# A change to a kernel

A Trainium2 kernel in raw Bass. Each change is traced through the code before it is run; then its result is given, and at the end why.

## The inputs

The reference program's inputs, by name, type and shape:

~~~text
x: float32 [16, 512, 512]
ctx_1024: float32 [16, 512, 512]
g_xattn: float32 [1]
g_ffn: float32 [1]
L0_ffn_w1: float32 [2048, 512]
L0_ffn_b1: float32 [2048]
L0_ffn_w2: float32 [512, 2048]
L0_ffn_b2: float32 [512]
~~~

## The kernel

This version passes the check below. Parts that the changes do not touch are left out, as marked.

~~~python
from contextlib import ExitStack
import concourse.bass as bass
from concourse import mybir
ALU = mybir.AluOpType
ACT = mybir.ActivationFunctionType
F32 = mybir.dt.float32
F32R = mybir.dt.float32r
F16 = mybir.dt.float16
F8 = mybir.dt.float8e4
P = 128
HEADS = 16
LOCAL = 128
NEG = -1e9
EPS = 1e-5
SLOTS = 64
BLK = 4
DC = 4
GRP = 4
JOBS = 2 * GRP
BIG = 3.0e38
ROWS = 3 * (512 // HEADS)
ST_LAG = 10
PV_LAG = 16
FFN_AT = 10
STACK_SLOTS = {1: 7, 2: 23, 3: 39, 0: 55}
OUT_SLOTS = {0: 31, 1: 47, 2: 63, 3: 15}
RSTD2_SLOT = 18
NORM_SLOTS = {0: 32, 1: 48, 2: 0, 3: 16}
XT_SLOTS = {0: 19, 1: 20, 2: 21, 3: 23}
NORM2_SLOTS = {0: 18, 1: 19, 2: 20, 3: 21}
STATS1_SLOTS = {0: 42, 1: 43, 2: 47, 3: 49}
Q_SLOTS = {0: 45, 1: 46, 2: 50, 3: 51}
Q_HI_SLOTS = {0: 47, 1: 48, 2: 51, 3: 52}
Q_LO_SLOTS = {0: 49, 1: 50, 2: 52, 3: 53}
K_SLOTS = {0: 47, 1: 48, 2: 49, 3: 50}
def window(qb):
    lo, hi = max(0, qb - 1), min(BLK - 1, qb + 1)
    return lo, hi - lo + 1, (lo - qb + 1) * P
def bank_jobs():
    jobs = []
    for g, slots in STACK_SLOTS.items():
        for j in range(JOBS):
            jobs.append((slots + j, 1, "stack", 1 if g == 0 else 0, g * JOBS + j))
    for g, n in OUT_SLOTS.items():
        jobs.append((n, 1, "out", -1 if g == 3 else 0, g))
    for tb in (0, 2):
        jobs.append((XT_SLOTS[tb], 1, "xt", -1, tb))
    for u in range(SLOTS // GRP):
        n = GRP * u + GRP + 1
        jobs.append((n % SLOTS, 0, "nmax", -(n // SLOTS), u))
    return sorted(jobs)
def flamingo_block(nc, x, ctx_in, g_xattn, g_ffn, w1, b1, w2, b2, out):
    NB, N, D = x.shape
    F = w1.shape[0]
    FT = F // P
    DH = D // HEADS
    SCALE = float(DH) ** -0.5
    assert N == BLK * P and D == DC * P and HEADS * BLK == SLOTS and FT * 3 + 16 == SLOTS
    def exists(s, rel):
        return 0 <= s + rel < NB
    with ExitStack() as stack:
        def sb(name, shape, dt):
            return stack.enter_context(nc.sbuf_tensor(name, shape, dt))
        def sem(name):
            return stack.enter_context(nc.semaphore(name))
        ctx_sb = [sb(f"ctx_sb{i}", [P, BLK, D], F32) for i in range(2)]
        x1 = [sb(f"x1_{i}", [P, BLK, D], F32) for i in range(2)]
        xr = sb("xr", [P, 2, D], F32)
        norm = sb("norm", [P, 2, D], F32)
        q_split = sb("q_split", [P, BLK, HEADS, 3, DH], F16)
        k_split = sb("k_split", [P, BLK, HEADS, 3, DH], F16)
        q_stack = sb("q_stack", [P, 2, GRP, N], F16)
        k_stack = sb("k_stack", [P, 2, GRP, N], F16)
        w1_hi = sb("w1_hi", [P, DC, F], F32R)
        w1_lo = sb("w1_lo", [P, DC, F], F32R)
        w2_q = sb("w2_q", [P, FT, D], F8)
# ... lines 77 to 83 left out
        attn = sb("attn", [P, BLK, P], F32)
# ... lines 85 to 88 left out
        ident16 = sb("ident16", [P, P], F16)
# ... lines 90 to 94 left out
        sums = sb("sums", [P, BLK, HEADS], F32)
        rsum = sb("rsum", [P, BLK, GRP], F32)
        stats1 = sb("stats1", [P, BLK, 6], F32)
        aggr1 = sb("aggr1", [P, BLK, 2], F32)
# ... lines 99 to 105 left out
        s_bank = [stack.enter_context(nc.psum_tensor(f"s_bank{i}", [P, 512], F32)) for i in range(2)]
        t_bank = [stack.enter_context(nc.psum_tensor(f"t_bank{i}", [P, 512], F32)) for i in range(2)]
        f_bank = [stack.enter_context(nc.psum_tensor(f"f_bank{i}", [P, 512], F32)) for i in range(2)]
        o_bank = stack.enter_context(nc.psum_tensor("o_bank", [P, 512], F32))
        m_bank = stack.enter_context(nc.psum_tensor("m_bank", [P, 512], F32))
        consts_ready = sem("consts_ready")
        picks_ready = sem("picks_ready")
# ... lines 113 to 119 left out
        ctx_landed = sem("ctx_landed")
        x1_landed = [sem(f"x1_landed{i}") for i in range(BLK)]
        xr_landed = [sem(f"xr_landed{i}") for i in range(2)]
        stored = [sem(f"stored{i}") for i in range(2)]
        scores_done = sem("scores_done")
        nmaxT_done = sem("nmaxT_done")
        st_done = sem("st_done")
        pv_done = sem("pv_done")
        stack_done = sem("stack_done")
        outT_done = sem("outT_done")
# ... lines 130 to 134 left out
        nmax_rows = sem("nmax_rows")
        stacked = sem("stacked")
        out_copied = sem("out_copied")
        rsum_done = sem("rsum_done")
        attn_done = sem("attn_done")
        x1_done = sem("x1_done")
        stats1_done, aggr1_done, veps1_done = sem("stats1_done"), sem("aggr1_done"), sem("veps1_done")
# ... lines 142 to 148 left out
        exp_done = sem("exp_done")
# ... lines 150 to 158 left out
        jobs = bank_jobs()
        w_pieces = FT + D // P * (F // 512)
        assert w_pieces == SLOTS // 2
        x_rows = x.rearrange("b (t p) d -> b t p d", p=P)
# ... lines 163 to 166 left out
        def shifted(n, lag):
            return (0, n - lag) if n >= lag else (-1, n - lag + SLOTS)
        def pairs():
            found = []
            for u in range(BLK * HEADS // GRP):
                kb = u % BLK
                lo, width, _ = window(kb)
                if kb > 0:
                    found.append((u, 0, True))
                if kb < BLK - 1:
                    found.append((u, (width - 1) * P, False))
            return found
        selects = pairs()
        def last_select(u):
            return sum(1 for v, _, _ in selects if v <= u)
        def xt_bank(tb):
            return m_bank if tb % 2 == 0 else f_bank[tb // 2 ^ 1]
        def pipeline(eng, body):
            for it in range(-1, 4):
                body(it, it)
            with eng.Fori(4, NB - 2, 2) as i:
                body(4, i)
                body(5, i + 1)
            for it in range(NB - 2, NB + 2):
                body(it, it)
        block = stack.enter_context(nc.Block())
        @block.sync
        def _(sp):
            for i, src in enumerate((g_xattn, g_ffn)):
                sp.dma_start(gates[:, i:i + 1], src.rearrange("(a n) -> a n", a=1).broadcast_to([P, 1])).then_inc(small_in, 16)
            sp.dma_start(b1_sb[:], b1.rearrange("(t p) -> p t", p=P), allow_slow_non_contiguous=True).then_inc(small_in, 16)
            sp.dma_start(norm[:, 1, :], b2.rearrange("(a n) -> a n", a=1).broadcast_to([P, D])).then_inc(small_in, 16)
            def body(s, e):
                if exists(s, 1):
                    if exists(s, -1):
                        sp.wait_ge(pv_done, e * 16)
                        sp.wait_ge(k_hi_done, (e + 1) * BLK)
                    sp.dma_start(ctx_sb[(s + 1) % 2][:], ctx_rows[e + 1]).then_inc(ctx_landed, 16)
                for tb in range(BLK):
                    if exists(s, -2):
                        sp.wait_ge(y_done, (e - 2) * BLK + tb + 1)
                        sp.dma_start(out_rows[e - 2, tb], y[:, tb % 2, :]).then_inc(stored[tb % 2], 16)
                    if exists(s, 0):
                        sp.dma_start(x1[s % 2][:, tb, :], x_rows[e, tb]).then_inc(x1_landed[tb], 16)
                if exists(s, 1):
                    for tb in range(BLK):
                        if tb >= 2:
                            sp.wait_ge(q_done, (e + 1) * BLK + tb - 1)
                        elif exists(s, 0):
                            sp.wait_ge(q_done, e * BLK + tb + 3)
                        sp.dma_start(xr[:, tb % 2, :], x_rows[e + 1, tb]).then_inc(xr_landed[tb % 2], 16)
            pipeline(nc.sync, body)
            for q in stored:
                sp.wait_ge(q, 16 * 2 * NB)
        @block.gpsimd
        def _(pool):
            nc.gpsimd.memset(ident[:], 0.0).then_inc(consts_ready, 1)
            nc.gpsimd.memset(ident16[:], 0.0).then_inc(consts_ready, 1)
            nc.gpsimd.memset(mask[:], 0.0).then_inc(consts_ready, 1)
            nc.gpsimd.memset(mhalf[:], -0.5).then_inc(consts_ready, 1)
            pool.wait_ge(consts_ready, 4)
            for t in (ident, ident16):
                nc.gpsimd.affine_select(out=t[:], in_=t[:], compare_op=ALU.not_equal, fill=1.0, base=0,
                                        pattern=[[-1, P]], channel_multiplier=1).then_inc(consts_ready, 1)
            nc.gpsimd.affine_select(out=mask[:], in_=mask[:], compare_op=ALU.is_ge, fill=NEG / SCALE, base=0,
                                    pattern=[[1, 3 * P]], channel_multiplier=-1).then_inc(consts_ready, 1)
            pool.wait_ge(consts_ready, 7)
            nc.gpsimd.affine_select(out=mask[:], in_=mask[:], compare_op=ALU.is_ge, fill=NEG / SCALE, base=2 * LOCAL,
                                    pattern=[[-1, 3 * P]], channel_multiplier=1).then_inc(consts_ready, 1)
            nc.gpsimd.memset(nmax[:], 0.0).then_inc(picks_ready, 1)
            pool.wait_ge(consts_ready, 8)
            pool.wait_ge(picks_ready, 1)
            nc.gpsimd.memset(k_stack[ROWS:P], 0.0).then_inc(picks_ready, 1)
            pool.wait_ge(picks_ready, 2)
            for part in range(2):
                for buf in range(2):
                    nc.gpsimd.affine_select(out=k_stack[ROWS:P, buf], in_=k_stack[ROWS:P, buf],
                                            compare_op=ALU.not_equal, fill=1.0, base=-GRP * part,
                                            pattern=[[-1, GRP], [0, N]], channel_multiplier=1).then_inc(picks_ready, 1)
                pool.wait_ge(picks_ready, 4 + 2 * part)
            def body(s, e):
                for n in range(SLOTS):
                    r, m = shifted(n, ST_LAG + GRP)
                    if m % GRP == 0 and exists(s, r):
                        u = m // GRP
                        pool.wait_ge(expt_done, (e + r) * SLOTS + m + GRP)
                        pool.sem_inc(waited["pool"], 1)
                        for v, col, before in selects:
                            if v == u:
                                block = probs_t[:, u % 2, :, col:col + P]
                                nc.gpsimd.affine_select(out=block, in_=block, compare_op=ALU.is_ge, fill=0.0, base=0,
                                                        pattern=[[0, GRP], [1 if before else -1, P]],
                                                        channel_multiplier=-1 if before else 1).then_inc(sel_done, 1)
                    if n == RSTD2_SLOT and exists(s, -1):
                        pool.wait_ge(veps2_done, e)
                        nc.gpsimd.tensor_tensor(rstd2[:], veps2[:], mhalf[:], ALU.pow).then_inc(rstd2_done, 1)
                    if exists(s, 1):
                        for tb in range(BLK):
                            if n == STATS1_SLOTS[tb]:
                                pool.wait_ge(veps1_done, (e + 1) * BLK + tb + 1)
                                nc.gpsimd.tensor_tensor(rstd1[:, tb:tb + 1], veps1[:, tb:tb + 1], mhalf[:, tb:tb + 1],
                                                        ALU.pow).then_inc(rstd1_done, 1)
                            if n == K_SLOTS[tb]:
                                pool.wait_ge(k_hi_done, (e + 1) * BLK + tb + 1)
                                nc.gpsimd.tensor_tensor(k_split[:, tb, :, 2, :],
                                                        ctx_sb[(s + 1) % 2][:, tb, :].rearrange("p (h d) -> p h d", h=HEADS),
                                                        k_split[:, tb, :, 0, :], ALU.subtract).then_inc(k_lo_done, 1)
            pipeline(nc.gpsimd, body)
        @block.scalar
        def _(act):
            def load_weights(k):
                t, c = divmod(k - FT, F // 512)
                src = w1_rows[k] if k < FT else w2_rows[t, c]
                act.dma_start(y[:, k % 2, :], src).then_inc(w_in[k % 2], 16)
# ... lines 281 to 284 left out
            def body(s, e):
                for n in range(SLOTS):
                    if exists(s, -1) and n - 1 in XT_SLOTS.values():
                        tb = [k for k in XT_SLOTS if XT_SLOTS[k] == n - 1][0]
                        act.wait_ge(xT_done, (e - 1) * BLK + tb + 1)
                        if tb == 0 and exists(s, -2):
                            act.wait_ge(ffn1_done, (e - 1) * FT)
                        nc.scalar.activation(xt_hi[:, :, tb * P:(tb + 1) * P],
                                             xt_bank(tb)[:].rearrange("p (c t) -> p c t", c=DC),
                                             ACT.Copy).then_inc(xt_hi_done, 1)
                    r, m = shifted(n, FFN_AT + 3)
                    if m >= 16 and (m - 16) % 3 == 0 and exists(s, r - 1):
                        f = (m - 16) // 3
                        act.wait_ge(ffn1_done, (e + r - 1) * FT + f + 1)
                        act.sem_inc(waited["act"], 1)
                        nc.scalar.activation(hq[:, f, :], f_bank[f % 2][:], ACT.Relu, bias=b1_sb[:, f:f + 1],
                                             saturate=False).then_inc(hq_done, 1)
                    r, m = shifted(n, ST_LAG + 1)
                    if exists(s, r):
                        u, width = m // GRP, window(m // GRP % BLK)[1]
                        act.wait_ge(st_done, (e + r) * SLOTS + m + 1)
                        if u >= 2 and m % GRP == 0:
                            act.wait_ge(pv_done, (e + r) * 16 + u - 1)
                        elif m % GRP == 0 and exists(s, r - 1):
                            act.wait_ge(pv_done, (e + r - 1) * 16 + 15 + u)
                        nc.scalar.activation(probs_t[:, u % 2, m % GRP, 0:width * P], t_bank[m % 2][:, 0:width * P],
                                             ACT.Exp, scale=SCALE).then_inc(expt_done, 1)
                    if exists(s, 0):
                        g, qb, h = n // 16, n // GRP % BLK, n // 16 * GRP + n % GRP
                        width = window(qb)[1]
                        act.wait_ge(max_done, e * SLOTS + n + 1)
                        scaled = masked[:, n % 2, 0:width * P]
                        nc.scalar.activation(scaled, scaled, ACT.Exp, bias=nbias[:, n:n + 1], scale=-1.0,
                                             accum_out=sums[:, qb, h:h + 1]).then_inc(exp_done, 1)
                    if exists(s, 1) and n in K_SLOTS.values():
                        tb = [k for k in K_SLOTS if K_SLOTS[k] == n][0]
                        if tb == 0:
                            act.wait_ge(ctx_landed, (e + 2) * 16)
                            if exists(s, 0):
                                act.wait_ge(stack_done, (e + 1) * BLK * JOBS)
                        nc.scalar.activation(k_split[:, tb, :, 0, :],
                                             ctx_sb[(s + 1) % 2][:, tb, :].rearrange("p (h d) -> p h d", h=HEADS),
                                             ACT.Copy).then_inc(k_hi_done, 1)
                    if exists(s, 1) and n in Q_HI_SLOTS.values():
                        tb = [k for k in Q_HI_SLOTS if Q_HI_SLOTS[k] == n][0]
                        act.wait_ge(q_done, (e + 1) * BLK + tb + 1)
                        nc.scalar.activation(q_split[:, tb, :, 0, :],
                                             norm[:, tb % 2, :].rearrange("p (h d) -> p h d", h=HEADS), ACT.Copy).then_inc(q_hi_done, 1)
                    if s == 0 and n % 2 == 1:
                        k = n // 2
                        act.wait_ge(w_t, k + 1)
                        if k + 2 < w_pieces:
                            load_weights(k + 2)
                        src = f_bank[k % 2][:].rearrange("p (c t) -> p c t", c=4)
                        if k < FT:
                            nc.scalar.activation(w1_hi[:, :, k * P:(k + 1) * P], src, ACT.Copy).then_inc(w_hi, 1)
                        else:
                            t, c = (k - FT) // (F // 512), (k - FT) % (F // 512)
                            nc.scalar.activation(w2_q[:, 4 * c:4 * c + 4, t * P:(t + 1) * P], src, ACT.Copy,
                                                 saturate=False).then_inc(w_hi, 1)
            pipeline(nc.scalar, body)
        @block.vector
        def _(dve):
            dve.wait_ge(small_in, 64)
            nc.vector.tensor_copy(b2_q[:], norm[:, 1, :]).then_inc(b2_ready, 1)
            def body(s, e):
                for n in range(SLOTS):
                    for slot, _, kind, rel, idx in jobs:
                        if kind == "stack" and slot == n - 1 and exists(s, rel):
                            g, j = idx // JOBS, idx % JOBS
                            dve.wait_ge(stack_done, (e + rel) * BLK * JOBS + idx + 1)
                            dst = (q_stack, k_stack)[j % 2]
                            nc.vector.tensor_copy(dst[0:ROWS, g % 2, j // 2, :], m_bank[0:ROWS, :].bitcast(F16)[:, 0:N]
                                                  ).then_inc(stacked, 1)
                    if exists(s, 0):
                        qb = n // GRP % BLK
                        _, width, col = window(qb)
                        dve.wait_ge(scores_done, e * SLOTS + n + 1)
                        if n >= 2 or exists(s, -1):
                            dve.wait_ge(exp_done, e * SLOTS + n - 1)
                        if n == 0 and s == 0:
                            dve.wait_ge(consts_ready, 8)
                        dve.sem_inc(waited["dve"], 1)
                        nc.vector.tensor_tensor_reduce(masked[:, n % 2, 0:width * P], s_bank[n % 2][:, 0:width * P],
                                                       mask[:, col:col + width * P], -SCALE, BIG, ALU.add, ALU.min,
                                                       accum_out=nbias[:, n:n + 1]).then_inc(max_done, 1)
                    if n % GRP == GRP - 1 and exists(s, 0):
                        u = n // GRP
                        dve.wait_ge(max_done, e * SLOTS + n + 1)
                        if u == 0 and s == 0:
                            dve.wait_ge(picks_ready, 6)
                        if u >= 2 or exists(s, -1):
                            dve.wait_ge(nmaxT_done, e * 16 + u - 1)
                        unit = nbias[:, n - GRP + 1:n + 1]
                        high, low = nmax[:, u % 2, 0:GRP], nmax[:, u % 2, GRP:2 * GRP]
                        nc.vector.tensor_scalar(high, unit, 1 / SCALE, None, ALU.mult).then_inc(nmax_hi_done, 1)
                        dve.wait_ge(nmax_hi_done, e * 16 + u + 1)
                        nc.vector.scalar_tensor_tensor(out=low, in0=unit, scalar=1 / SCALE, in1=high, op0=ALU.mult,
                                                       op1=ALU.subtract).then_inc(nmax_done, 1)
                    r, m = shifted(n, GRP + 1)
                    if m % GRP == 0 and exists(s, r):
                        u, g, qb = m // GRP, m // 16, m // GRP % BLK
                        dve.wait_ge(nmaxT_done, (e + r) * 16 + u + 1)
                        nc.vector.tensor_copy(
                            q_stack[ROWS:P, g % 2, :, qb * P:(qb + 1) * P],
                            m_bank[ROWS:P, :].bitcast(F16)[:, 0:P].unsqueeze(1).broadcast_to([P - ROWS, GRP, P])
                        ).then_inc(nmax_rows, 1)
                    r, m = shifted(n, PV_LAG + 1)
                    if m % 16 == 12 and exists(s, r):
                        g = m // 16
                        dve.wait_ge(pv_done, (e + r) * 16 + 4 * g + 4)
                        if g > 0 or exists(s, r - 1):
                            dve.wait_ge(outT_done, (e + r) * BLK + g)
                        nc.vector.tensor_copy(out_t[:], o_bank[:]).then_inc(out_copied, 1)
                    for g, slot in NORM_SLOTS.items():
                        r = -1 if g >= 2 else 0
                        if slot == n and exists(s, r):
                            dve.wait_ge(exp_done, (e + r) * SLOTS + 16 * (g + 1))
                            nc.vector.reciprocal(rsum[:], sums[:, :, g * GRP:(g + 1) * GRP]).then_inc(rsum_done, 1)
                            dve.wait_ge(rsum_done, (e + r) * BLK + g + 1)
                            dve.wait_ge(outT_done, (e + r) * BLK + g + 1)
                            nc.vector.tensor_tensor(attn[:].rearrange("p t (h d) -> p t h d", h=GRP),
                                                    m_bank[:].rearrange("p (t h d) -> p t h d", t=BLK, h=GRP),
                                                    rsum[:].unsqueeze(3).broadcast_to([P, BLK, GRP, DH]),
                                                    ALU.mult).then_inc(attn_done, 1)
                            dve.wait_ge(attn_done, (e + r) * BLK + g + 1)
                            if g == 0:
                                for q in x1_landed:
                                    dve.wait_ge(q, (e + r + 1) * 16)
                                dve.wait_ge(gates_ready, 1)
                            cols = x1[(s + r) % 2][:, :, g * P:(g + 1) * P]
                            nc.vector.scalar_tensor_tensor(out=cols, in0=attn[:], scalar=tg[:, 0:1], in1=cols,
                                                           op0=ALU.mult, op1=ALU.add).then_inc(x1_done, 1)
                    if exists(s, -1):
                        if n in (16, 17):
                            for tb in (2 * (n - 16), 2 * (n - 16) + 1):
                                dve.wait_ge(x1_done, e * BLK)
                                nc.vector.bn_stats(stats2[:, tb, :], x1[(s - 1) % 2][:, tb, :]).then_inc(stats2_done, 1)
                        if n == 17:
                            for tb in range(BLK):
                                dve.wait_ge(stats2_done, (e - 1) * BLK + tb + 1)
                                dve.sem_inc(waited["dve"], 1)
                                nc.vector.bn_aggr(aggr2[:, tb, :], stats2[:, tb, :]).then_inc(aggr2_done, 1)
                            dve.wait_ge(aggr2_done, e * BLK)
                            nc.vector.tensor_scalar(veps2[:], aggr2[:, :, 1], EPS, None, ALU.add
                                                    ).then_inc(veps2_done, 1)
                        if n in NORM2_SLOTS.values():
# ... lines 432 to 436 left out
                            nc.vector.tensor_scalar(norm[:, tb % 2, :], x1[(s - 1) % 2][:, tb, :], aggr2[:, tb, 0:1],
                                                    rstd2[:, tb:tb + 1], ALU.subtract, ALU.mult).then_inc(norm2_done, 1)
                        if n - 1 in XT_SLOTS.values():
                            tb = [k for k in XT_SLOTS if XT_SLOTS[k] == n - 1][0]
# ... lines 441 to 461 left out
                    if exists(s, 1):
                        for tb in range(BLK):
                            if n == STATS1_SLOTS[tb]:
                                dve.wait_ge(xr_landed[tb % 2], (e + 1) * 32 + 16 * (tb // 2) + 16)
                                nc.vector.bn_stats(stats1[:, tb, :], xr[:, tb % 2, :]).then_inc(stats1_done, 1)
                                dve.wait_ge(stats1_done, (e + 1) * BLK + tb + 1)
                                dve.sem_inc(waited["dve"], 1)
                                nc.vector.bn_aggr(aggr1[:, tb, :], stats1[:, tb, :]).then_inc(aggr1_done, 1)
                                dve.wait_ge(aggr1_done, (e + 1) * BLK + tb + 1)
                                nc.vector.tensor_scalar(veps1[:, tb:tb + 1], aggr1[:, tb, 1:2], EPS, None, ALU.add
# ... lines 472 to 476 left out
                            if n == Q_LO_SLOTS[tb]:
                                dve.wait_ge(q_hi_done, (e + 1) * BLK + tb + 1)
                                nc.vector.tensor_tensor(q_split[:, tb, :, 1, :],
                                                        norm[:, tb % 2, :].rearrange("p (h d) -> p h d", h=HEADS),
                                                        q_split[:, tb, :, 0, :], ALU.subtract).then_inc(q_lo_done, 1)
                                nc.vector.tensor_copy(q_split[:, tb, :, 2, :], q_split[:, tb, :, 0, :]
                                                      ).then_inc(q_dup_done, 1)
                            if n == Q_SLOTS[tb]:
                                dve.wait_ge(rstd1_done, (e + 1) * BLK + tb + 1)
                                if tb >= 2:
                                    dve.wait_ge(q_lo_done, (e + 1) * BLK + tb - 1)
                                nc.vector.tensor_scalar(norm[:, tb % 2, :], xr[:, tb % 2, :], aggr1[:, tb, 0:1],
                                                        rstd1[:, tb:tb + 1], ALU.subtract, ALU.mult).then_inc(q_done, 1)
                    if s == 0 and n % 2 == 1 and n // 2 < FT:
                        k = n // 2
                        dve.wait_ge(w_hi, k + 1)
                        cols = (slice(None), slice(None), slice(k * P, (k + 1) * P))
                        nc.vector.tensor_tensor(w1_lo[cols], f_bank[k % 2][:].rearrange("p (c t) -> p c t", c=4),
# ... lines 495 to 497 left out
        def _(pe):
            pe.wait_ge(consts_ready, 8)
            def wait_bank(s, e, at):
                for back in range(1, 3 * len(jobs)):
                    shift, k = divmod(at - back, len(jobs))
                    _, _, kind, rel, idx = jobs[k]
                    if exists(s + shift, rel):
                        b = e + shift + rel
                        if kind == "stack":
                            pe.wait_ge(stacked, b * BLK * JOBS + idx + 1)
                        elif kind == "out":
                            pe.wait_ge(attn_done, b * BLK + idx + 1)
                        elif kind == "nmax":
                            pe.wait_ge(nmax_rows, b * 16 + idx + 1)
                        else:
                            pe.wait_ge(xt_lo_done, b * BLK + idx + 1)
                        return
            def transpose_norm(bank, b, tb):
                pe.wait_ge(norm2_done, b * BLK + tb + 1)
                for c in range(DC):
                    last = nc.tensor.transpose(bank[:, c * P:(c + 1) * P], norm[:, tb % 2, c * P:(c + 1) * P], ident[:])
                last.then_inc(xT_done, 1)
            def bank_job(s, e, at):
                _, _, kind, rel, idx = jobs[at]
                wait_bank(s, e, at)
                b = e + rel
                if kind == "stack":
                    g, j = idx // JOBS, idx % JOBS
                    h = g * GRP + j // 2
                    if idx == 0:
                        pe.wait_ge(q_lo_done, (b + 1) * BLK)
                        pe.wait_ge(q_dup_done, (b + 1) * BLK)
                        pe.wait_ge(k_dup_done, (b + 1) * BLK)
                        pe.wait_ge(k_lo_done, (b + 1) * BLK)
                    src = (q_split, k_split)[j % 2]
                    for tb in range(BLK):
                        last = nc.tensor.transpose(m_bank[0:ROWS, :].bitcast(F16)[:, tb * P:(tb + 1) * P],
                                                   src[:, tb, h, :, :].rearrange("p a d -> p (a d)"), ident16[:])
                    last.then_inc(stack_done, 1)
                elif kind == "out":
                    pe.wait_ge(out_copied, b * BLK + idx + 1)
                    for tb in range(BLK):
                        last = nc.tensor.transpose(m_bank[:, tb * P:(tb + 1) * P], out_t[:, tb * P:(tb + 1) * P],
                                                   ident[:])
                    last.then_inc(outT_done, 1)
                elif kind == "nmax":
                    pe.wait_ge(nmax_done, b * 16 + idx + 1)
                    nc.tensor.transpose(m_bank[ROWS:P, :].bitcast(F16)[:, 0:P], nmax[:, idx % 2, :],
                                        ident16[:]).then_inc(nmaxT_done, 1)
                else:
                    transpose_norm(xt_bank(idx), b, idx)
            def ffn(s, e, n, half):
                back, n = shifted(n, FFN_AT)
                s, e = s + back, e + back
                if n < 16:
                    if exists(s, -2):
                        tb, b = n // 4, e - 2
                        for k in range(2 * half, 2 * half + 2):
                            f = n % 4 * 4 + k
                            if tb == 0:
                                if f == 0:
                                    pe.wait_ge(hq_done, b * FT + FT - 1)
                                if f == 12:
                                    pe.wait_ge(hq_done, (b + 1) * FT)
                            elif f == 0:
                                if tb == 1:
                                    pe.wait_ge(hq_done, (b + 1) * FT)
                                elif tb == 2 or not exists(s, -1):
                                    pe.wait_ge(y16_done, b * BLK + tb - 1)
                                else:
                                    pe.wait_ge(xt_lo_done, (b + 1) * BLK + 2)
                            if f == 0 or (f == 12 and tb == 0):
                                pe.sem_inc(waited["pe"], 1)
                            last = nc.tensor.matmul(f_bank[tb % 2][:], hq[:, f, tb * P:(tb + 1) * P], w2_q[:, f, :],
                                                    start=(f == 0), stop=(f == FT - 1))
                        if f == FT - 1:
                            last.then_inc(ffn2_done, 1)
                elif exists(s, -1):
                    f, b = (n - 16) // 3, e - 1
                    for k in range(2 * half, 2 * half + 2):
                        i = (n - 16) % 3 * 4 + k
                        if i == 0:
                            if f == 0:
                                pe.wait_ge(xt_lo_done, (b + 1) * BLK)
                                if s == 1:
                                    pe.wait_ge(w_hi, w_pieces)
                                    pe.wait_ge(w_lo, FT)
                            if f >= 2:
                                pe.wait_ge(hq_done, b * FT + f - 1)
                            elif exists(s, -2):
                                pe.wait_ge(y16_done, (b - 1) * BLK + f + 3)
                        w, xt = ((w1_hi, xt_hi), (w1_hi, xt_lo), (w1_lo, xt_hi))[i // DC]
                        last = nc.tensor.matmul(f_bank[f % 2][:], w[:, i % DC, f * P:(f + 1) * P], xt[:, i % DC, :],
                                                start=(i == 0), stop=(i == 11))
                    if i == 11:
                        last.then_inc(ffn1_done, 1)
            def body(s, e):
                for n in range(SLOTS):
                    if exists(s, 0):
                        g, qb, h4 = n // 16, n // GRP % BLK, n % GRP
                        lo, width, _ = window(qb)
                        if n % 16 == 0:
                            pe.wait_ge(stacked, e * BLK * JOBS + (g + 1) * JOBS)
                        if n >= 2 or exists(s, -1):
                            pe.wait_ge(max_done, e * SLOTS + n - 1)
                        nc.tensor.matmul(s_bank[n % 2][:, 0:width * P], q_stack[0:ROWS, g % 2, h4, qb * P:(qb + 1) * P],
                                         k_stack[0:ROWS, g % 2, h4, lo * P:(lo + width) * P],
                                         start=True, stop=True).then_inc(scores_done, 1)
                    ffn(s, e, n, 0)
                    for at, (slot, end, _, rel, _) in enumerate(jobs):
                        if slot == n and not end and exists(s, rel):
                            bank_job(s, e, at)
                    r, m = shifted(n, ST_LAG)
                    if exists(s, r):
                        g, kb, h4 = m // 16, m // GRP % BLK, m % GRP
                        lo, width, _ = window(kb)
                        if h4 == 0:
                            pe.wait_ge(nmax_rows, (e + r) * 16 + g * BLK + min(kb + 2, BLK))
                        if m >= 2 or exists(s, r - 1):
                            pe.wait_ge(expt_done, (e + r) * SLOTS + m - 1)
                        nc.tensor.matmul(t_bank[m % 2][:, 0:width * P], k_stack[:, g % 2, h4, kb * P:(kb + 1) * P],
                                         q_stack[:, g % 2, h4, lo * P:(lo + width) * P],
                                         start=True, stop=True).then_inc(st_done, 1)
                    ffn(s, e, n, 1)
                    r, m = shifted(n, PV_LAG)
                    if m % GRP == 0 and exists(s, r):
# ... lines 624 to 628 left out
                        for first, count in ([(0, width)] if kb in (0, BLK - 1) else [(0, 2), (2, 1)]):
                            for h4 in range(GRP):
                                h = u // BLK * GRP + h4
                                last = nc.tensor.matmul(
# ... lines 633 to 635 left out
                                    start=(kb == 0), stop=(kb == BLK - 1))
                        last.then_inc(pv_done, 1)
                    for at, (slot, end, _, rel, _) in enumerate(jobs):
                        if slot == n and end and exists(s, rel):
# ... lines 640 to 656 left out
_INS = ["x", "ctx_1024", "g_xattn", "g_ffn", "L0_ffn_w1", "L0_ffn_b1", "L0_ffn_w2", "L0_ffn_b2"]
def kernel(**inputs):
# ... lines 659 to 664 left out
    for name in _INS:
        a = _np.ascontiguousarray(inputs[name])
        arrays[f"in_{name}"] = a
        args.append(nc.dram_tensor(f"in_{name}", a.shape, _mybir.dt.from_np(a.dtype), kind="ExternalInput").ap())
    shape = inputs["x"].shape
    args.append(nc.dram_tensor("out_y", shape, _mybir.dt.float32, kind="ExternalOutput").ap())
# ... lines 671 to 674 left out
~~~

## The check

Each version is built for the chip and then run in the instruction-level simulator with its race detector on. The run must end, and the outputs must be finite and agree with the reference within bounds. A version can fail by a data race, a semaphore race, a deadlock, NaN or inf, wrong values, a read of memory that it has not written, or a refusal by the build. The simulator fills memory that was never written with NaN and refuses most reads of bytes that still belong to an earlier tile.

## Change 1, to the kernel above

~~~diff
--- before.py
+++ after.py
@@ -16,7 +16,6 @@
 BLK = 4
 DC = 4
 GRP = 4
-JOBS = 2 * GRP
 BIG = 3.0e38
 ROWS = 3 * (512 // HEADS)
 ST_LAG = 10
@@ -26,6 +25,7 @@
 OUT_SLOTS = {0: 31, 1: 47, 2: 63, 3: 15}
 RSTD2_SLOT = 18
 NORM_SLOTS = {0: 32, 1: 48, 2: 0, 3: 16}
+RSUM_SLOTS = {0: 29, 1: 45, 2: 61, 3: 13}
 XT_SLOTS = {0: 19, 1: 20, 2: 21, 3: 23}
 NORM2_SLOTS = {0: 18, 1: 19, 2: 20, 3: 21}
 STATS1_SLOTS = {0: 42, 1: 43, 2: 47, 3: 49}
@@ -39,8 +39,8 @@
 def bank_jobs():
     jobs = []
     for g, slots in STACK_SLOTS.items():
-        for j in range(JOBS):
-            jobs.append((slots + j, 1, "stack", 1 if g == 0 else 0, g * JOBS + j))
+        for h4 in range(GRP):
+            jobs.append((slots + 2 * h4, 1, "stack", 1 if g == 0 else 0, g * GRP + h4))
     for g, n in OUT_SLOTS.items():
         jobs.append((n, 1, "out", -1 if g == 3 else 0, g))
     for tb in (0, 2):
@@ -69,8 +69,7 @@
         norm = sb("norm", [P, 2, D], F32)
         q_split = sb("q_split", [P, BLK, HEADS, 3, DH], F16)
         k_split = sb("k_split", [P, BLK, HEADS, 3, DH], F16)
-        q_stack = sb("q_stack", [P, 2, GRP, N], F16)
-        k_stack = sb("k_stack", [P, 2, GRP, N], F16)
+        stacks = sb("stacks", [P, 2, GRP, 2, N], F16)
         w1_hi = sb("w1_hi", [P, DC, F], F32R)
         w1_lo = sb("w1_lo", [P, DC, F], F32R)
         w2_q = sb("w2_q", [P, FT, D], F8)
@@ -197,22 +196,26 @@
             sp.dma_start(b1_sb[:], b1.rearrange("(t p) -> p t", p=P), allow_slow_non_contiguous=True).then_inc(small_in, 16)
             sp.dma_start(norm[:, 1, :], b2.rearrange("(a n) -> a n", a=1).broadcast_to([P, D])).then_inc(small_in, 16)
             def body(s, e):
+                if s == -1:
+                    for tb in range(BLK):
+                        sp.dma_start(x1[0][:, tb, :], x_rows[0, tb]).then_inc(x1_landed[tb], 16)
                 if exists(s, 1):
                     if exists(s, -1):
                         sp.wait_ge(pv_done, e * 16)
+                    if exists(s, 0):
                         sp.wait_ge(k_hi_done, (e + 1) * BLK)
                     sp.dma_start(ctx_sb[(s + 1) % 2][:], ctx_rows[e + 1]).then_inc(ctx_landed, 16)
                 for tb in range(BLK):
                     if exists(s, -2):
                         sp.wait_ge(y_done, (e - 2) * BLK + tb + 1)
                         sp.dma_start(out_rows[e - 2, tb], y[:, tb % 2, :]).then_inc(stored[tb % 2], 16)
-                    if exists(s, 0):
+                    if exists(s, 0) and s > 0:
                         sp.dma_start(x1[s % 2][:, tb, :], x_rows[e, tb]).then_inc(x1_landed[tb], 16)
-                if exists(s, 1):
+                if exists(s, 1) and s >= 0:
                     for tb in range(BLK):
                         if tb >= 2:
                             sp.wait_ge(q_done, (e + 1) * BLK + tb - 1)
-                        elif exists(s, 0):
+                        elif s > 0:
                             sp.wait_ge(q_done, e * BLK + tb + 3)
                         sp.dma_start(xr[:, tb % 2, :], x_rows[e + 1, tb]).then_inc(xr_landed[tb % 2], 16)
             pipeline(nc.sync, body)
@@ -234,16 +237,6 @@
             nc.gpsimd.affine_select(out=mask[:], in_=mask[:], compare_op=ALU.is_ge, fill=NEG / SCALE, base=2 * LOCAL,
                                     pattern=[[-1, 3 * P]], channel_multiplier=1).then_inc(consts_ready, 1)
             nc.gpsimd.memset(nmax[:], 0.0).then_inc(picks_ready, 1)
-            pool.wait_ge(consts_ready, 8)
-            pool.wait_ge(picks_ready, 1)
-            nc.gpsimd.memset(k_stack[ROWS:P], 0.0).then_inc(picks_ready, 1)
-            pool.wait_ge(picks_ready, 2)
-            for part in range(2):
-                for buf in range(2):
-                    nc.gpsimd.affine_select(out=k_stack[ROWS:P, buf], in_=k_stack[ROWS:P, buf],
-                                            compare_op=ALU.not_equal, fill=1.0, base=-GRP * part,
-                                            pattern=[[-1, GRP], [0, N]], channel_multiplier=1).then_inc(picks_ready, 1)
-                pool.wait_ge(picks_ready, 4 + 2 * part)
             def body(s, e):
                 for n in range(SLOTS):
                     r, m = shifted(n, ST_LAG + GRP)
@@ -321,7 +314,7 @@
                         if tb == 0:
                             act.wait_ge(ctx_landed, (e + 2) * 16)
                             if exists(s, 0):
-                                act.wait_ge(stack_done, (e + 1) * BLK * JOBS)
+                                act.wait_ge(stack_done, (e + 1) * HEADS)
                         nc.scalar.activation(k_split[:, tb, :, 0, :],
                                              ctx_sb[(s + 1) % 2][:, tb, :].rearrange("p (h d) -> p h d", h=HEADS),
                                              ACT.Copy).then_inc(k_hi_done, 1)
@@ -330,8 +323,9 @@
                         act.wait_ge(q_done, (e + 1) * BLK + tb + 1)
                         nc.scalar.activation(q_split[:, tb, :, 0, :],
                                              norm[:, tb % 2, :].rearrange("p (h d) -> p h d", h=HEADS), ACT.Copy).then_inc(q_hi_done, 1)
-                    if s == 0 and n % 2 == 1:
-                        k = n // 2
+                    r, m = shifted(n, 1)
+                    if s + r == 0 and m % 2 == 1:
+                        k = m // 2
                         act.wait_ge(w_t, k + 1)
                         if k + 2 < w_pieces:
                             load_weights(k + 2)
@@ -345,17 +339,38 @@
             pipeline(nc.scalar, body)
         @block.vector
         def _(dve):
+            dve.wait_ge(consts_ready, 8)
+            for buf in range(2):
+                high, low = (ident16[ROWS:P, c:c + GRP].unsqueeze(2).broadcast_to([P - ROWS, GRP, N])
+                             for c in (ROWS, ROWS + GRP))
+                nc.vector.tensor_tensor(stacks[ROWS:P, buf, :, 1, :], high, low, ALU.add).then_inc(picks_ready, 1)
             dve.wait_ge(small_in, 64)
             nc.vector.tensor_copy(b2_q[:], norm[:, 1, :]).then_inc(b2_ready, 1)
             def body(s, e):
                 for n in range(SLOTS):
                     for slot, _, kind, rel, idx in jobs:
                         if kind == "stack" and slot == n - 1 and exists(s, rel):
-                            g, j = idx // JOBS, idx % JOBS
-                            dve.wait_ge(stack_done, (e + rel) * BLK * JOBS + idx + 1)
-                            dst = (q_stack, k_stack)[j % 2]
-                            nc.vector.tensor_copy(dst[0:ROWS, g % 2, j // 2, :], m_bank[0:ROWS, :].bitcast(F16)[:, 0:N]
-                                                  ).then_inc(stacked, 1)
+                            dve.wait_ge(stack_done, (e + rel) * HEADS + idx + 1)
+                            nc.vector.tensor_copy(
+                                stacks[0:ROWS, idx // GRP % 2, idx % GRP],
+                                m_bank[0:ROWS, :].bitcast(F16).rearrange("p (a t) -> p a t", a=2)).then_inc(stacked, 1)
+                    r, m = shifted(n, GRP + 1)
+                    if m % GRP == 0 and exists(s, r):
+                        u, g, qb = m // GRP, m // 16, m // GRP % BLK
+                        dve.wait_ge(nmaxT_done, (e + r) * 16 + u + 1)
+                        nc.vector.tensor_copy(
+                            stacks[ROWS:P, g % 2, :, 0, qb * P:(qb + 1) * P],
+                            m_bank[ROWS:P, :].bitcast(F16)[:, 0:P].unsqueeze(1).broadcast_to([P - ROWS, GRP, P])
+                        ).then_inc(nmax_rows, 1)
+                    for g, slot in NORM_SLOTS.items():
+                        r = -1 if g >= 2 else 0
+                        if slot == n and exists(s, r):
+                            dve.wait_ge(rsum_done, (e + r) * BLK + g + 1)
+                            dve.wait_ge(outT_done, (e + r) * BLK + g + 1)
+                            nc.vector.tensor_tensor(attn[:].rearrange("p t (h d) -> p t h d", h=GRP),
+                                                    m_bank[:].rearrange("p (t h d) -> p t h d", t=BLK, h=GRP),
+                                                    rsum[:].unsqueeze(3).broadcast_to([P, BLK, GRP, DH]),
+                                                    ALU.mult).then_inc(attn_done, 1)
                     if exists(s, 0):
                         qb = n // GRP % BLK
                         _, width, col = window(qb)
@@ -372,7 +387,7 @@
                         u = n // GRP
                         dve.wait_ge(max_done, e * SLOTS + n + 1)
                         if u == 0 and s == 0:
-                            dve.wait_ge(picks_ready, 6)
+                            dve.wait_ge(picks_ready, 3)
                         if u >= 2 or exists(s, -1):
                             dve.wait_ge(nmaxT_done, e * 16 + u - 1)
                         unit = nbias[:, n - GRP + 1:n + 1]
@@ -381,14 +396,6 @@
                         dve.wait_ge(nmax_hi_done, e * 16 + u + 1)
                         nc.vector.scalar_tensor_tensor(out=low, in0=unit, scalar=1 / SCALE, in1=high, op0=ALU.mult,
                                                        op1=ALU.subtract).then_inc(nmax_done, 1)
-                    r, m = shifted(n, GRP + 1)
-                    if m % GRP == 0 and exists(s, r):
-                        u, g, qb = m // GRP, m // 16, m // GRP % BLK
-                        dve.wait_ge(nmaxT_done, (e + r) * 16 + u + 1)
-                        nc.vector.tensor_copy(
-                            q_stack[ROWS:P, g % 2, :, qb * P:(qb + 1) * P],
-                            m_bank[ROWS:P, :].bitcast(F16)[:, 0:P].unsqueeze(1).broadcast_to([P - ROWS, GRP, P])
-                        ).then_inc(nmax_rows, 1)
                     r, m = shifted(n, PV_LAG + 1)
                     if m % 16 == 12 and exists(s, r):
                         g = m // 16
@@ -399,14 +406,6 @@
                     for g, slot in NORM_SLOTS.items():
                         r = -1 if g >= 2 else 0
                         if slot == n and exists(s, r):
-                            dve.wait_ge(exp_done, (e + r) * SLOTS + 16 * (g + 1))
-                            nc.vector.reciprocal(rsum[:], sums[:, :, g * GRP:(g + 1) * GRP]).then_inc(rsum_done, 1)
-                            dve.wait_ge(rsum_done, (e + r) * BLK + g + 1)
-                            dve.wait_ge(outT_done, (e + r) * BLK + g + 1)
-                            nc.vector.tensor_tensor(attn[:].rearrange("p t (h d) -> p t h d", h=GRP),
-                                                    m_bank[:].rearrange("p (t h d) -> p t h d", t=BLK, h=GRP),
-                                                    rsum[:].unsqueeze(3).broadcast_to([P, BLK, GRP, DH]),
-                                                    ALU.mult).then_inc(attn_done, 1)
                             dve.wait_ge(attn_done, (e + r) * BLK + g + 1)
                             if g == 0:
                                 for q in x1_landed:
@@ -415,6 +414,11 @@
                             cols = x1[(s + r) % 2][:, :, g * P:(g + 1) * P]
                             nc.vector.scalar_tensor_tensor(out=cols, in0=attn[:], scalar=tg[:, 0:1], in1=cols,
                                                            op0=ALU.mult, op1=ALU.add).then_inc(x1_done, 1)
+                    for g, slot in RSUM_SLOTS.items():
+                        r = -1 if g == 3 else 0
+                        if slot == n and exists(s, r):
+                            dve.wait_ge(exp_done, (e + r) * SLOTS + 16 * (g + 1))
+                            nc.vector.reciprocal(rsum[:], sums[:, :, g * GRP:(g + 1) * GRP]).then_inc(rsum_done, 1)
                     if exists(s, -1):
                         if n in (16, 17):
                             for tb in (2 * (n - 16), 2 * (n - 16) + 1):
@@ -462,8 +466,12 @@
                     if exists(s, 1):
                         for tb in range(BLK):
                             if n == STATS1_SLOTS[tb]:
-                                dve.wait_ge(xr_landed[tb % 2], (e + 1) * 32 + 16 * (tb // 2) + 16)
-                                nc.vector.bn_stats(stats1[:, tb, :], xr[:, tb % 2, :]).then_inc(stats1_done, 1)
+                                if s == -1:
+                                    dve.wait_ge(x1_landed[tb], 16)
+                                else:
+                                    dve.wait_ge(xr_landed[tb % 2], e * 32 + 16 * (tb // 2) + 16)
+                                rows = x1[0][:, tb, :] if s == -1 else xr[:, tb % 2, :]
+                                nc.vector.bn_stats(stats1[:, tb, :], rows).then_inc(stats1_done, 1)
                                 dve.wait_ge(stats1_done, (e + 1) * BLK + tb + 1)
                                 dve.sem_inc(waited["dve"], 1)
                                 nc.vector.bn_aggr(aggr1[:, tb, :], stats1[:, tb, :]).then_inc(aggr1_done, 1)
@@ -485,10 +493,12 @@
                                 dve.wait_ge(rstd1_done, (e + 1) * BLK + tb + 1)
                                 if tb >= 2:
                                     dve.wait_ge(q_lo_done, (e + 1) * BLK + tb - 1)
-                                nc.vector.tensor_scalar(norm[:, tb % 2, :], xr[:, tb % 2, :], aggr1[:, tb, 0:1],
+                                rows = x1[0][:, tb, :] if s == -1 else xr[:, tb % 2, :]
+                                nc.vector.tensor_scalar(norm[:, tb % 2, :], rows, aggr1[:, tb, 0:1],
                                                         rstd1[:, tb:tb + 1], ALU.subtract, ALU.mult).then_inc(q_done, 1)
-                    if s == 0 and n % 2 == 1 and n // 2 < FT:
-                        k = n // 2
+                    r, m = shifted(n, 2)
+                    if s + r == 0 and m % 2 == 1 and m // 2 < FT:
+                        k = m // 2
                         dve.wait_ge(w_hi, k + 1)
                         cols = (slice(None), slice(None), slice(k * P, (k + 1) * P))
                         nc.vector.tensor_tensor(w1_lo[cols], f_bank[k % 2][:].rearrange("p (c t) -> p c t", c=4),
@@ -504,7 +514,7 @@
                     if exists(s + shift, rel):
                         b = e + shift + rel
                         if kind == "stack":
-                            pe.wait_ge(stacked, b * BLK * JOBS + idx + 1)
+                            pe.wait_ge(stacked, b * HEADS + idx + 1)
                         elif kind == "out":
                             pe.wait_ge(attn_done, b * BLK + idx + 1)
                         elif kind == "nmax":
@@ -522,17 +532,16 @@
                 wait_bank(s, e, at)
                 b = e + rel
                 if kind == "stack":
-                    g, j = idx // JOBS, idx % JOBS
-                    h = g * GRP + j // 2
                     if idx == 0:
                         pe.wait_ge(q_lo_done, (b + 1) * BLK)
                         pe.wait_ge(q_dup_done, (b + 1) * BLK)
                         pe.wait_ge(k_dup_done, (b + 1) * BLK)
                         pe.wait_ge(k_lo_done, (b + 1) * BLK)
-                    src = (q_split, k_split)[j % 2]
-                    for tb in range(BLK):
-                        last = nc.tensor.transpose(m_bank[0:ROWS, :].bitcast(F16)[:, tb * P:(tb + 1) * P],
-                                                   src[:, tb, h, :, :].rearrange("p a d -> p (a d)"), ident16[:])
+                    for a, src in enumerate((q_split, k_split)):
+                        for tb in range(BLK):
+                            col = a * N + tb * P
+                            last = nc.tensor.transpose(m_bank[0:ROWS, :].bitcast(F16)[:, col:col + P],
+                                                       src[:, tb, idx, :, :].rearrange("p a d -> p (a d)"), ident16[:])
                     last.then_inc(stack_done, 1)
                 elif kind == "out":
                     pe.wait_ge(out_copied, b * BLK + idx + 1)
@@ -597,16 +606,16 @@
                         g, qb, h4 = n // 16, n // GRP % BLK, n % GRP
                         lo, width, _ = window(qb)
                         if n % 16 == 0:
-                            pe.wait_ge(stacked, e * BLK * JOBS + (g + 1) * JOBS)
+                            pe.wait_ge(stacked, e * HEADS + (g + 1) * GRP)
                         if n >= 2 or exists(s, -1):
                             pe.wait_ge(max_done, e * SLOTS + n - 1)
-                        nc.tensor.matmul(s_bank[n % 2][:, 0:width * P], q_stack[0:ROWS, g % 2, h4, qb * P:(qb + 1) * P],
-                                         k_stack[0:ROWS, g % 2, h4, lo * P:(lo + width) * P],
+                        nc.tensor.matmul(s_bank[n % 2][:, 0:width * P], stacks[0:ROWS, g % 2, h4, 0, qb * P:(qb + 1) * P],
+                                         stacks[0:ROWS, g % 2, h4, 1, lo * P:(lo + width) * P],
                                          start=True, stop=True).then_inc(scores_done, 1)
-                    ffn(s, e, n, 0)
                     for at, (slot, end, _, rel, _) in enumerate(jobs):
                         if slot == n and not end and exists(s, rel):
                             bank_job(s, e, at)
+                    ffn(s, e, n, 0)
                     r, m = shifted(n, ST_LAG)
                     if exists(s, r):
                         g, kb, h4 = m // 16, m // GRP % BLK, m % GRP
@@ -615,8 +624,8 @@
                             pe.wait_ge(nmax_rows, (e + r) * 16 + g * BLK + min(kb + 2, BLK))
                         if m >= 2 or exists(s, r - 1):
                             pe.wait_ge(expt_done, (e + r) * SLOTS + m - 1)
-                        nc.tensor.matmul(t_bank[m % 2][:, 0:width * P], k_stack[:, g % 2, h4, kb * P:(kb + 1) * P],
-                                         q_stack[:, g % 2, h4, lo * P:(lo + width) * P],
+                        nc.tensor.matmul(t_bank[m % 2][:, 0:width * P], stacks[:, g % 2, h4, 1, kb * P:(kb + 1) * P],
+                                         stacks[:, g % 2, h4, 0, lo * P:(lo + width) * P],
                                          start=True, stop=True).then_inc(st_done, 1)
                     ffn(s, e, n, 1)
                     r, m = shifted(n, PV_LAG)
~~~

### Trace

1. The hunks, in order:
- `JOBS` goes and `RSUM_SLOTS` arrives. Stack jobs fall to one per head, at slots 7, 9, 11, 13 and likewise from 23, 39, 55.
- `q_stack` and `k_stack` merge into `stacks[P,2,GRP,2,N]`.
- Sync: batch 0 loads into `x1[0]` at s=-1. `xr` starts with batch 1, and the `k_hi_done` wait now covers s=0.
- Pool: the picks build is removed.
- Scalar: the `stack_done` count changes, and the weight copy moves one slot later.
- Vector: picks are built there. The stack, nmax and attn copies move ahead of the max reduce, rsum moves to 29/45/61/13, and batch 0 statistics read `x1[0]`. The `w1_lo` work moves to slot 2k+3.
- PE: each head job does eight transposes, the counts use `HEADS`, and the nmax bank jobs run before `ffn` half 0.

2. Job shape. `m_bank[0:ROWS].bitcast(F16)` is [96, 1024]. q goes to columns 0..511 and k to 512..1023, so the last column is 1023 and exactly one 2 KiB bank is filled. The Trainium skill says a 2-byte transpose overwrites and never accumulates, in aligned pairs here. The copy reads [96,2,512] into `stacks[0:96, buf, h4]`, also [96,2,512]. Both match.

3. Counts. `stack_done` and `stacked` rise 16 per batch. At s=-1, slots 55..61 give 1..4. At s=0, slots 7..13 give 5..8, 23..29 give 9..12, 39..45 give 13..16, and then 55 gives 17 = 1*16+0+1. The scores at n=16 wait for 8, which the DVE supplies at slot 14. ACT at slot 47 waits for (e+1)*16, reached at slot 45, so `k_split` and `q_split` are free before rewriting.

4. Does a merged k and q copy overwrite a head still being read? Group 1 uses buffer 1, last used by group 3 with m=48..63 at PE slots 58..73. Head 0 is last read at m=60, slot 6, and its job ends slot 7. Head 1: slot 7 against job 9. Head 2: slot 8 against 11. Head 3: slot 9 against 13. The copy waits for `stack_done`, and matmuls complete in program order. Group 0 repeats this from 55, where head 0 was last read at m=44, slot 54. The margin holds for all four heads.

5. Are the new picks the same, and are they there before the first read? The old code put ones at partitions 96+h and 100+h for head h. `ident16[96:128, 96:100]` is one at p=96+h, and columns 100..103 are one at p=100+h. Their sum over [32,4,512] gives identical values, with zeros elsewhere. The DVE waits for `consts_ready` 8 first. Both inputs start at partition 96, the same quadrant. `picks_ready` is 1 (nmax memset) + 2 = 3, all awaited before the first nmax write. The PE reads rows 96..127 only after `nmax_rows`, later on the DVE. The removed pool waits guarded only the removed instructions; the body on pool does not use the mask.

6. Can moving the nmax copy ahead of the max reduce make a cycle? At slot 9 the DVE waits for the PE's nmax job at slot 9. The PE before it runs score 9, needing `max_done` through index 7, then `wait_bank` on stack@7, copied at DVE slot 8. `nmax_done` for u=1 comes from DVE slot 7. Slot 8's ST needs `expt_done` from ACT slot 7 or earlier, whose own waits need DVE slots up to 6. Nothing needs DVE slot 9. At slot 21 the prior job is xt@19, released by `xt_lo` at DVE slot 20. FFN's tb=3 wait for `xt_lo_done` +2 falls at slot 22, later than this, and DVE slot 21 supplies it. At slot 1, u=15 follows out@63, released by attn at DVE slot 0. No cycle is found.

7. The moved attn. At slot 32 it waits for outT from PE slot 31's end. That job needs `out_copied` (DVE 29) and stack@29 (DVE 30). The ST there is m=21, needing ACT slot 30, which needs DVE slot 29. For g=3, `out_copied` is at 13, the job at 15, attn at 16. All producers precede.

8. Does a single `rsum` survive? The writes at 29, 45, 61, 13 are followed by reads at 32, 48, 0, 16, and each read is fenced by the `attn_done` wait before the next write. g=2 uses r=0 at slot 61 and r=-1 at slot 0, the same batch; its count is 4b+3 in both. g=3 reads sums at slot 13 of the next trip, before ACT rewrites those columns at 48. `exp_done` covers 16(g+1) columns of work, and the `rsum_done` wait closes the same-engine read after write.

9. Input loads. At s=-1 each `x1_landed[tb]` reaches 16; s=0 skips the load, so slot 32 still expects 16. The s=1 load follows `pv_done` 16 on the sync queue, so no second increment can meet the early wait. `x1[0]` is updated only at s=0 slot 32, after its q reads. `xr_landed` for batch 1 is e*32+16 = 16 at s=0, then 32 for tb=2, whose load waits for `q_done` 5. At s=1, tb=0 waits for `q_done` 7, batch 1's tb=2. Correct rotation.

10. Without the s=-1 `xr` waits, could batch 1's context increment meet the wait for `ctx_landed` 16? The new `exists(s, 0)` guard requires `k_hi_done` 4 first, which follows ACT's wait. That is precisely the necessary fence.

11. Weights. ACT handles piece k at slot 2k+2; k=31 falls at s=1, n=0, where `s + r == 0`. DVE handles k<16 at 2k+3 after `w_hi`. FFN at s=1 slot 26 waits for all 32. The xt transpose into `f_bank[1]` at s=1 slot 20 waits for `norm2_done`, behind DVE waits for `exp_done` past ACT slot 0. The PE piece transposes are partly left out; nothing is assumed about their waits.

12. PE order. Running nmax before `ffn` half 0 touches only `m_bank`, so the open `f_bank` accumulations keep their written bits. The buffer total is unchanged: `stacks` has the bytes of the two old tensors.

13. Weighing. The riskiest new access is the joint overwrite of a head's q and k in `stacks`, closed by `dve.wait_ge(stack_done, (e + rel) * HEADS + idx + 1)` behind the last ST read. Next is the early context load, closed by the `k_hi_done` wait. No printed line leads to a fault; the remaining risk is in the unseen weight transposes. The forecast is a pass.

Verdict before the run: it passes the check (chance of passing: 87 in 100).

### Result

The version passed the check.

## Why change 1 passed

A near version failed with a semaphore race:

~~~text
SemaphoreRace: Activation (I-1092) waits for semaphore $110 ctx_landed >= 16, which can be met by SP (I-60) (incremented it to 16) and also by SP (I-61) (incremented it to 32): on hardware the wait may pass after either.
~~~

From that version to this one (the hunks that bear on the fault; 4 others are left out):

~~~diff
--- before.py
+++ after.py
@@ -202,4 +203,5 @@
                     if exists(s, -1):
                         sp.wait_ge(pv_done, e * 16)
+                    if exists(s, 0):
                         sp.wait_ge(k_hi_done, (e + 1) * BLK)
                     sp.dma_start(ctx_sb[(s + 1) % 2][:], ctx_rows[e + 1]).then_inc(ctx_landed, 16)
~~~

The easiest place to break was the start-up of the sync queue. The change drops the `xr` loads at s=-1, and with them the queue's waits for `q_done` 1 and 2. The near version kept `sp.wait_ge(k_hi_done, (e + 1) * BLK)` under `exists(s, -1)`, false at s=0. Sync could then issue batch 1's `ctx_sb` load straight after batch 0's. These are likely I-61 (to 32) and I-60 (to 16). Scalar's wait at s=-1, `(e + 2) * 16` = 16, could be met by either.

The passing version puts that wait under `if exists(s, 0):`. At e=0 it asks for `k_hi_done` 4. Those four increments come from Scalar activations that follow its `ctx_landed` wait in program order, so the second increment cannot precede it.

The deciding rule, from the message, is that different, unordered increments must not be able to meet one wait. The Trainium skill adds the chip side: two DMAs in flight on one semaphore can fill the count before the first has fully landed.

In the old kernel the `q_done` 2 wait held sync back. The printed lines do not show its link to Scalar's wait, so that protection is only likely. The slot moves of attn and rsum play no part in the message.

The trace in hindsight. The forecast was right. Step 10 decided it: it names the early wait for 16 and the `k_hi_done` 4 fence.

Step 1 is false in "The stack, nmax and attn copies move ahead of the max reduce": the stack copy already stood ahead, and only nmax and attn moved.

Step 9 is false in "`x1[0]` is updated only at s=0 slot 32": batch 0 is updated four times, at slots 32 and 48 of s=0 and 0 and 16 of s=1, all after the q reads.

The counts in steps 3, 4, 6, 7 and 8 recount correctly. Step 11 rested partly on left-out PE weight transposes and step 6 on the left-out `xt_lo` lines. The pass settles both doubts for the simulator only; the chip was not run.

To carry over. When a change removes start-up loads from a DMA queue, list the waits that went with them and check that the next load on a shared semaphore is still held until the consumer's earlier wait has passed, or at least until the increments which that wait counts have arrived. Evaluate each `exists` guard at s=-1 and s=0.
